# A change to a kernel

A Trainium2 kernel in raw Bass. Each change is traced through the code before it is run; then its result is given, and at the end why.

## The inputs

From the reference program:

~~~python
kernel_name = 'mk_seq_preln_d1_jaxref_r4_84cfb2'
~~~

The reference program's inputs, by name, type and shape:

~~~text
L0_attn_x: float32 [16, 512, 256]
L0_attn_qkv_w: float32 [256, 768]
L0_attn_qkv_b: float32 [768]
L0_attn_proj_w: float32 [256, 256]
L0_attn_proj_b: float32 [256]
L0_attn_norm1_g: float32 [256]
L0_attn_norm1_b: float32 [256]
L0_attn_norm2_g: float32 [256]
L0_attn_norm2_b: float32 [256]
L0_attn_fc1_w: float32 [256, 1024]
L0_attn_fc1_b: float32 [1024]
L0_attn_fc2_w: float32 [1024, 256]
L0_attn_fc2_b: float32 [256]
L0_ffn_alpha: float32 []
L0_ffn_w_gate: float32 [256, 8]
L0_ffn_b_gate: float32 [8]
L0_ffn_W1m: float32 [256, 1024]
L0_ffn_b1m: float32 [1024]
L0_ffn_W2m: float32 [1024, 256]
L0_ffn_b2m: float32 [256]
L0_ffn_W1e: float32 [8, 256, 1024]
L0_ffn_b1e: float32 [8, 1024]
L0_ffn_W2e: float32 [8, 1024, 256]
L0_ffn_b2e: float32 [8, 256]
~~~

## The kernel

This version passes the check below. Parts that the changes do not touch are left out, as marked.

~~~python
from contextlib import ExitStack
import concourse.bass as bass
from concourse import mybir
P = 128
EPS = 1e-5
N_POOL = 23
class Plan:
    def __init__(self):
        self.ops, self.count, self.per, self.stage, self.final = [], {}, {}, None, {}
    def op(self, engine, kind, index, make, waits=(), dma=False, apart=False):
        if kind is not None:
            self.per[kind] = self.per.get(kind, 0) + (16 if dma else 1)
            assert (kind, index) not in self.count, (kind, index)
            self.count[(kind, index)] = self.per[kind]
        self.ops.append((self.stage, engine, kind, make, list(waits), 16 if dma else 1, apart))
    def emit(self, name, engine, sems, row_of, last=False):
        for stage, eng, kind, make, waits, amount, apart in self.ops:
            if eng != name or stage not in row_of:
                continue
            row = row_of[stage]
            least = {}
            for w in waits:
                key, back = w if isinstance(w[1], Back) else (w, Back(0))
                if back.runs < 0 and last:
                    continue
                for k in self.final[key[1]] if key[0] == "bank" else [key]:
                    at = (1 - back.runs) * self.per[k[0]] + self.count[k]
                    least[k[0]] = max(at, least.get(k[0], at))
            for k, at in least.items():
                engine.wait_ge(sems[k], row * self.per[k] + at)
            if apart:
                engine.sem_inc(self.idle, 1)
            made = make(engine, row)
            if kind is not None:
                made.then_inc(sems[kind], amount)
class Back:
    def __init__(self, runs):
        self.runs = runs
def before(kind, index):
    return ((kind, index), Back(1))
def beside(kind, index):
    return ((kind, index), Back(-1))
def build(nc, x, qkv_w, qkv_b, proj_w, proj_b, g1, b1, g2, b2, fc1_w, fc1_b, fc2_w, fc2_b,
          alpha, w_gate, b_gate, W1m, b1m, W2m, b2m, W1e, b1e, W2e, b2e, out):
    f32, f32r, u32 = mybir.dt.float32, mybir.dt.float32r, mybir.dt.uint32
    ALU, ACT, AX = mybir.AluOpType, mybir.ActivationFunctionType, mybir.AxisListType
    ROWS, T, D = x.shape
    HID = fc1_w.shape[1]
    E = w_gate.shape[1]
    KD, KH, NT = D // P, HID // P, T // P
    HD, RAD = 16, 7
    HS = 4
    QB = P // HS
    NB = T // QB
    KW = 48
    G = 2
    UB = NB // 2
    NP_ = UB // 2
    LEFT = 8
    ZW = LEFT + T + 26
    NCH = 3 * KH
    NX = 2 * KH
    RING = 4
    with ExitStack() as ctx:
        def sb(name, shape, dt=f32):
            return ctx.enter_context(nc.sbuf_tensor(name, shape, dt))
        def pair(name, shape):
            return [sb(f"{name}_hi", shape, f32r), sb(f"{name}_lo", shape, f32r)]
        wqkv = pair("wqkv", [P, KD, 3 * D])
        wproj = pair("wproj", [P, KD, D])
        wf1 = pair("wf1", [P, KD, HID])
        wf2 = pair("wf2", [P, KH, D])
        wm1 = pair("wm1", [P, KD, HID])
        wm2 = pair("wm2", [P, KH, D])
        CW = KD * P + D
        raw = sb("raw", [P, RING, CW])
# ... lines 77 to 89 left out
        pr = sb("pr", [P, 2, 2, G, 4, 64])
# ... lines 91 to 105 left out
        NSM = E * KH + 2 * KH + 2 * KD + 4 * KD
        small = sb("small", [NSM, P])
        smallT = sb("smallT", [P, NSM])
# ... lines 109 to 122 left out
        NR = 3 * E + 3
# ... lines 124 to 128 left out
        psB = ctx.enter_context(nc.psum_tensor("psB", [P, 4, 512], f32))
        psA = ctx.enter_context(nc.psum_tensor("psA", [P, 4, 512], f32))
# ... lines 131 to 136 left out
        op = p.op
        def three(eng, dst, a, b, start, stop):
            for n, (u, v) in enumerate(((0, 0), (0, 1), (1, 0))):
                last = eng.matmul(dst, a[u], b[v], start=start and n == 0, stop=stop and n == 2)
            return last
        freed = {b: None for b in range(4)}
        def use(bank, readers):
            freed[bank] = readers
        def bankwait(bank):
            return [(("bank", bank), Back(1))] if freed[bank] is None else list(freed[bank])
        def ffn_weights(n):
            s, e, m = n % RING, n // KH, n % KH
            def load1(sp, row, s=s, e=e, m=m):
                ex = regs[e]
                return sp.dma_start(raw[:, s, 0:KD * P].rearrange("p (k n) -> p k n", k=KD),
                                    W1e[bass.ds(ex, 1), :, m * P:(m + 1) * P].rearrange("a (k p) n -> p (a k) n", p=P))
            def load2(sp, row, s=s, e=e, m=m):
                ex = regs[e]
                return sp.dma_start(raw[:, s, KD * P:], W2e[bass.ds(ex, 1), m * P:(m + 1) * P, :].rearrange("a p n -> p (a n)"))
# ... lines 156 to 158 left out
        def ffn_split(n):
            s = n % RING
            free = ("down", KH + n - RING) if n >= RING else before("down", NCH - RING + n)
            op("act", "w_hi", n, lambda a, r, s=s: a.activation(wx[0][:, s, :], raw[:, s, :], ACT.Copy),
               [(f"raw{s}", (n, 1)), free])
            op("dve", "w_lo", n, lambda v, r, s=s: v.tensor_tensor(wx[1][:, s, :], raw[:, s, :], wx[0][:, s, :].bitcast(f32), ALU.subtract),
               [("w_hi", n)])
        def chunk_weights(m):
            if m < KH:
                return ([[w[:, k, m * P:(m + 1) * P] for w in wm1] for k in range(KD)], [w[:, m, :] for w in wm2])
            s = (m - KH) % RING
            return ([[w[:, s, k * P:(k + 1) * P] for w in wx] for k in range(KD)], [w[:, s, KD * P:] for w in wx])
        def h_split(kinds, m, pos, up_key, src, func, bias, h_free, t_free):
            op("act", kinds[0], m, lambda a, r: a.activation(hf[:, pos, :], src, func, bias=bias), [up_key] + t_free)
            op("act", kinds[1], m, lambda a, r: a.activation(hr[0][:, pos, :], hf[:, pos, :], ACT.Copy),
               [(kinds[0], m)] + h_free)
            op("dve", kinds[2], m, lambda v, r: v.tensor_tensor(hr[1][:, pos, :], hf[:, pos, :], hr[0][:, pos, :].bitcast(f32), ALU.subtract),
               [(kinds[1], m)])
        def ffn_up(m):
            w1, _ = chunk_weights(m)
            waits = [("z3_lo", 1)] if m == 0 else []
            if m >= KH:
                waits += [("w_lo", m - KH)]
            waits += [("gelu", m - 2)] if m >= 2 else [before("gelu", NCH - 2 + m)]
            def mm(pe, r, m=m):
                for k in range(KD):
                    last = three(pe, psB[:, m % 2, :], w1[k], [z[:, k, :] for z in z3], k == 0, k == KD - 1)
                return last
            op("pe", "up", m, mm, waits)
        SPLIT = 16
        order = [("f", m) for m in range(SPLIT)] + [("m", m) for m in range(KH)] + [("f", m) for m in range(SPLIT, NCH)]
        def ring_free(q):
            me = order[q][0]
            prev, m = order[q - 2]
            if me == "f" and prev == "f":
                return ([("down", m)], [("h_lo", m)]) if q >= 2 else ([before("down", m)], [before("h_lo", m)])
            if me == "m" and prev == "m":
                return [("mdown", m)], [("mh_lo", m)]
            if me == "m":
                return [before("down", m)], [before("h_lo", m)]
            own = order[q - 2 - KH][1]
            return [beside("mdown", m), ("down", own)], [beside("mh_lo", m), ("h_lo", own)]
        def ffn_hidden(m, q):
            if m < KH:
                bias = smallT[:, oM + m:oM + m + 1]
            else:
                bias = b1x[:, (m - KH) // KH, m % KH:m % KH + 1]
            h_free, t_free = ring_free(q)
            h_split(("gelu", "h_hi", "h_lo"), m, q % 2, ("up", m), psB[:, m % 2, :], ACT.Gelu_apprx_tanh, bias,
                    h_free, t_free + ([("b1x", 1)] if m == KH else []))
# ... lines 209 to 214 left out
            def mm(pe, r, j=j, m=m):
                for i in range(NT):
                    a = [h[:, q % 2, i * P:(i + 1) * P] for h in hr]
                    last = three(pe, psB[:, 2 + i // 2, (i % 2) * D:(i % 2 + 1) * D], a, w2,
                                 j == 0 and i % 2 == 0, j == KH - 1 and i % 2 == 1)
                return last
# ... lines 221 to 228 left out
        regs = {}
        def route_load():
            def load(sp, row):
                for e in range(2):
                    regs[e] = sp.value_load(idx[0:1, e:e + 1], min_val=0, max_val=E - 1)
            op("sp", None, None, lambda sp, row: load(sp, row), [("idx", 0)], apart=True)
        def route_bcast():
            b = 0
            def mm(pe, r):
                pe.matmul(psA[:, b, 0:NR], ones[:, :], rrow[:, :], start=True, stop=True)
                return pe.matmul(psA[0:E + 1, b, 256:256 + P], rrow[:, 2 * E:3 * E + 1], ones[:, :], start=True, stop=True)
# ... lines 240 to 244 left out
            for k in range(2):
# ... lines 246 to 249 left out
                op("dve", "b1x", k, lambda v, r, k=k: v.tensor_reduce(b1x[:, k, :], b1t[:, :, :], AX.X, ALU.add),
                   [("b1t", k), before("gelu", NCH - 1)])
        def route_bias():
            b = 1
            op("pe", "route2", 0, lambda pe, r: pe.matmul(psA[:, b, 0:D], cb[:, :], b2all[:, :], start=True, stop=True),
               [("cb", 0), ("bank", b)])
            op("dve", "acc0", 0, lambda v, r: v.tensor_tensor(
                acc[:, :, :], sx[:, :, :], psA[:, b, 0:D].unsqueeze(1).to_broadcast([P, NT, D]), ALU.add),
               [("route2", 0), before("store", 0), ("x2", 1)])
            use(b, [before("acc0", 0)])
        def stats(n, src, ready):
            for i in range(NT):
                op("dve", "st", (n, i), lambda v, r, i=i: v.bn_stats(st[:, i, :], src[:, i, :]),
                   (ready[i] if i < len(ready) else []) + ([("mv", (n - 1, i))] if n else [before("mv", (2, i))]))
                op("dve", "mv", (n, i), lambda v, r, i=i, n=n: v.bn_aggr(mv[:, n, i, :], st[:, i, :]),
                   [("st", (n, i))] + ([before("rp", (6, 8, 10)[n])] if i == 0 else []), apart=True)
        rp = [0]
        def pool_small(dst, a, b_, o, extra=()):
            n = rp[0]
            rp[0] += 1
            op("pool", "rp", n, lambda g, r: g.tensor_tensor(dst, a, b_, o),
               ([("rp", n - 1)] if n else []) + list(extra))
        def rstd(n, last_reader):
            var = mv[:, n, :, 1]
            pool_small(rs[:, 2 * n, :], var, epst[:, :], ALU.add, [("mv", (n, NT - 1))] + last_reader)
            pool_small(rs[:, 2 * n + 1, :], rs[:, 2 * n, :], mhalf[:, :], ALU.pow)
        epst = sb("epst", [P, NT])
        rn = sb("rn", [P, 3, NT])
        def norm1_stats():
            stats(0, xin, [[before("xload", 0)]])
            rstd(0, [before("y", NT - 1)])
            r0, v0 = rs[:, 1, :], mv[:, 0, :, 1]
            pool_small(rn[:, 0, :], v0, r0, ALU.mult)
            pool_small(rn[:, 0, :], rn[:, 0, :], r0, ALU.mult)
            pool_small(rn[:, 0, :], rn[:, 0, :], epst[:, :], ALU.add)
            pool_small(rn[:, 1, :], rn[:, 0, :], mhalf[:, :], ALU.pow)
            pool_small(rn[:, 2, :], rn[:, 1, :], r0, ALU.mult)
        def norm1_apply():
            for i in range(NT):
                op("dve", "z", (0, i), lambda v, r, i=i: v.tensor_scalar(
                    tm[:, i, :], xin[:, i, :], mv[:, 0, i, 0:1], rn[:, 2, i:i + 1], ALU.subtract, ALU.mult),
                   [("rp", 6), before("tr3", 1)] if i == 0 else [])
            for i in range(NT):
                op("dve", "y", i, lambda v, r, i=i: v.tensor_scalar(
                    y[:, i, :], xin[:, i, :], mv[:, 0, i, 0:1], rs[:, 1, i:i + 1], ALU.subtract, ALU.mult),
                   [before("sx", 0)] if i == 0 else [])
            op("pool", "yb", 0, lambda g, r: g.tensor_tensor(
                y[:, :, :], y[:, :, :], bproj[:, :].unsqueeze(1).to_broadcast([P, NT, D]), ALU.add), [("y", NT - 1)])
        def transposes(kind, c, bank, waits):
            def mm(pe, r):
                for i in range(NT):
                    last = pe.transpose(psA[:, bank, i * P:(i + 1) * P], tm[:, i, c * P:(c + 1) * P], ident[:, :])
                return last
            op("pe", kind, c, mm, waits + bankwait(bank))
        def split_T(kind, c, bank, src_key, gain, bias, dst, off, free, banks_reader):
            op("act", kind + "_f", c, lambda a, r: a.activation(zf[:, :], psA[:, bank, :], ACT.Identity, bias=bias, scale=gain),
               [src_key, banks_reader])
            use(bank, [(kind + "_f", c)])
            op("act", kind + "_hi", c, lambda a, r: a.activation(dst[0][:, c, off:off + T], zf[:, :], ACT.Copy),
               [(kind + "_f", c)] + free)
            op("dve", kind + "_lo", c, lambda v, r: v.tensor_tensor(
                dst[1][:, c, off:off + T], zf[:, :], dst[0][:, c, off:off + T].bitcast(f32), ALU.subtract),
               [(kind + "_hi", c)])
        def split_plain(kind, c, bank, src_key, dst, off, free, accum=None):
            op("act", kind + "_hi", c, lambda a, r: a.activation(dst[0][:, c, off:off + T], psA[:, bank, :], ACT.Identity, accum_out=accum)
               if accum is not None else a.activation(dst[0][:, c, off:off + T], psA[:, bank, :], ACT.Identity),
               [src_key] + free)
            op("dve", kind + "_lo", c, lambda v, r: v.tensor_tensor(
                dst[1][:, c, off:off + T], psA[:, bank, :], dst[0][:, c, off:off + T].bitcast(f32), ALU.subtract),
               [(kind + "_hi", c)])
            use(bank, [(kind + "_lo", c)])
        def tr1(c):
            transposes("tr1", c, 2 + c, [("z", (0, NT - 1))])
            zf_free = ("t1_lo", 0) if c else before("t2_lo", 1)
            split_T("t1", c, 2 + c, ("tr1", c), smallT[:, oG1 + c:oG1 + c + 1], smallT[:, oB1 + c:oB1 + c + 1],
                    zT, LEFT, [before("mup", KH - 1)], zf_free)
        def qk(c):
            for which, bank in ((1, 0), (0, 1)):
                col = which * D + c * P
                def mm(pe, r, bank=bank, col=col):
                    for k in range(KD):
                        last = three(pe, psA[:, bank, :], [w[:, k, col:col + P] for w in wqkv],
                                     [z[:, k, LEFT:LEFT + T] for z in zT], k == 0, k == KD - 1)
                    return last
                op("pe", "qk", (c, which), mm, [("t1_lo", 1)] + bankwait(bank))
                j = which * KD + c
                bias = smallT[:, oQK + j:oQK + j + 1]
# ... lines 337 to 357 left out
            use(1, [("qm", (2 * c + 1, HS - 1))])
        def values(n):
            bank = 2 + n % 2
            def mm(pe, r):
                for j in range(2):
                    base = LEFT - RAD + (4 * n + j) * QB
                    for k in range(KD):
                        last = three(pe, psA[:, bank, j * D:(j + 1) * D], [z[:, k, base:base + P] for z in zT],
                                     [w[:, k, 2 * D:] for w in wqkv], k == 0, k == KD - 1)
                return last
# ... lines 368 to 379 left out
        def place(j):
            return 2 * (j % 2) + j // 2
        def score(u, b0):
            th = u % 2
            for h in range(2):
                bank = b0 + h
                def mm(pe, r, h=h, bank=bank):
                    for j in range(4):
                        b = 4 * h + j
                        dst = psA[:, bank, 0:4 * G * KW].rearrange("p (g b k) -> p g b k", g=G, k=KW)[:, :, place(j), :]
                        last = pe.matmul(dst, qm[:, th, b, :], kb[:, th, b, :].rearrange("p (g k) -> p g k", g=G),
                                         start=True, stop=True)
                    return last
                op("pe", "score", (u, h), mm, [("qm", (u, HS - 1)), ("kb", (u, 1))] + bankwait(bank))
                op("dve", "masked", (u, h), lambda v, r, h=h, bank=bank: v.scalar_tensor_tensor(
                    pr[:, th, h, :, :, 0:KW].rearrange("p g b k -> p (g b) k"),
                    psA[:, bank, 0:4 * G * KW].rearrange("p (n k) -> p n k", k=KW), HD ** -0.5,
                    band[:, :].unsqueeze(1).to_broadcast([P, 4 * G, KW]), ALU.mult, ALU.add),
                   [("score", (u, h)), ("trp", (u - 2, 1)) if u >= 2 else before("trp", (u + 2, 1))])
                use(bank, [("masked", (u, h))])
        def softmax(u):
            th = u % 2
            s = pr[:, th, :, :, :, 0:KW].rearrange("p t g b k -> p (t g b) k")
            op("dve", "smax", u, lambda v, r: v.tensor_reduce(smax[:, th, :], s, AX.X, ALU.max), [("masked", (u, 1))])
            op("dve", "shift", u, lambda v, r: v.tensor_tensor(
                s, s, smax[:, th, :].unsqueeze(2).to_broadcast([P, UB * G, KW]), ALU.subtract), [("smax", u)])
            op("act", "exp", u, lambda a, r: a.activation(s, s, ACT.Exp), [("shift", u)])
            op("dve", "ssum", u, lambda v, r: v.tensor_reduce(ssum[:, th, :], s, AX.X, ALU.add), [("exp", u)])
            op("dve", "rinv", u, lambda v, r: v.reciprocal(
                rinv[:, u, :, :, :].rearrange("p t g b -> p (t g b)"), ssum[:, th, :]), [("ssum", u)])
        def probT(u, b0):
            th = u % 2
            for g in range(G):
                bank = b0 + g
                def mm(pe, r, g=g, bank=bank):
                    for j in range(NP_):
                        last = pe.transpose(psA[:, bank, j * P:(j + 1) * P], pr[:, th, j // 2, g, 2 * (j % 2):2 * (j % 2) + 2, :].rearrange("p b k -> p (b k)"), ident[:, :])
                    return last
                op("pe", "trp", (u, g), mm, [("exp", u)] + bankwait(bank))
                op("act", "pT", (u, g), lambda a, r, g=g, bank=bank: a.activation(
                    pT[:, g, :, :].rearrange("p j q -> p (j q)"), psA[:, bank, :], ACT.Copy),
                   [("trp", (u, g)), ("av", (u - 1, g)) if u else before("av", (3, g))])
                use(bank, [("pT", (u, g))])
        def attend(u, b0):
            c, th = divmod(u, 2)
            for g in range(G):
                bank = b0 + g
                def mm(pe, r, g=g, bank=bank):
                    for j in range(NP_):
                        last = pe.matmul(psA[:, bank, j * P:(j + 1) * P], pT[:, g, j, :],
                                         vb[:, th * NP_ + j, c * G + g, :], start=True, stop=True)
                    return last
# ... lines 432 to 443 left out
            for g in range(G):
                use(b0 + g, [("att", (u, HS - 1, P // QB - 1))])
        def attT(c, bank):
            transposes("trA", c, bank, [("att", (3, HS - 1, P // QB - 1))])
            split_plain("tA", c, bank, ("trA", c), zT, LEFT, [("val", NB // 4 - 1), ("qk", (1, 0))])
        def project(b0):
            for h in range(2):
                bank = b0 + h
                def mm(pe, r, h=h, bank=bank):
                    for j in range(2):
                        i = 2 * h + j
                        for k in range(KD):
                            last = three(pe, psA[:, bank, j * D:(j + 1) * D],
                                         [z[:, k, LEFT + i * P:LEFT + (i + 1) * P] for z in zT],
                                         [w[:, k, :] for w in wproj], k == 0, k == KD - 1)
                    return last
                op("pe", "proj", h, mm, [("tA_lo", 1)] + bankwait(bank))
                sl = y[:, 2 * h:2 * h + 2, :].rearrange("p i n -> p (i n)")
                op("dve", "x1", h, lambda v, r, bank=bank, sl=sl: v.tensor_tensor(sl, sl, psA[:, bank, :], ALU.add),
                   [("proj", h), ("yb", 0)])
                use(bank, [("x1", h)])
        def norm2():
            stats(1, y, [[("x1", 0)], [], [("x1", 1)], []])
            op("pool", "sx", 0, lambda g, r: g.tensor_tensor(sx[:, :, :], xin[:, :, :], y[:, :, :], ALU.add),
               [("x1", 1), before("acc0", 0)])
            rstd(1, [before("z", (1, NT - 1))])
            op("pool", "sxb", 0, lambda g, r: g.tensor_tensor(
                sx[:, :, :], sx[:, :, :], bfc2[:, :].unsqueeze(1).to_broadcast([P, NT, D]), ALU.add), [("sx", 0)])
            for i in range(NT):
                op("dve", "z", (1, i), lambda v, r, i=i: v.tensor_scalar(
                    tm[:, i, :], y[:, i, :], mv[:, 1, i, 0:1], rs[:, 3, i:i + 1], ALU.subtract, ALU.mult),
                   [("rp", 8), ("trA", 1)] if i == 0 else [])
        def tr2(c, bank):
            transposes("tr2", c, bank, [("z", (1, NT - 1))])
            split_T("t2", c, bank, ("tr2", c), smallT[:, oG2 + c:oG2 + c + 1], smallT[:, oB2 + c:oB2 + c + 1],
                    zT, LEFT, [("proj", 1)], ("t2_lo", 0) if c else ("t1_lo", 1))
        def mlp_up(m):
            def mm(pe, r):
                for k in range(KD):
                    last = three(pe, psA[:, m % 2, :], [w[:, k, m * P:(m + 1) * P] for w in wf1],
                                 [z[:, k, LEFT:LEFT + T] for z in zT], k == 0, k == KD - 1)
                return last
            op("pe", "mup", m, mm, [("t2_lo", 1)] + bankwait(m % 2))
            use(m % 2, [("mgelu", m)])
        def mlp_hidden(m, q):
            h_free, t_free = ring_free(q)
            h_split(("mgelu", "mh_hi", "mh_lo"), m, q % 2, ("mup", m), psA[:, m % 2, :], ACT.Gelu,
                    smallT[:, oF + m:oF + m + 1], h_free, t_free)
        def mlp_down(m, q):
            def mm(pe, r):
                for i in range(NT):
                    a = [h[:, q % 2, i * P:(i + 1) * P] for h in hr]
                    last = three(pe, psA[:, 2 + i // 2, (i % 2) * D:(i % 2 + 1) * D], a, [w[:, m, :] for w in wf2],
                                 m == 0 and i % 2 == 0, m == KH - 1 and i % 2 == 1)
                return last
            op("pe", "mdown", m, mm, [("mh_lo", m)] + (bankwait(2) + bankwait(3) if m == 0 else []))
            if m == KH - 1:
                for h in range(2):
                    sl = sx[:, 2 * h:2 * h + 2, :].rearrange("p i n -> p (i n)")
                    op("dve", "x2", h, lambda v, r, h=h, sl=sl: v.tensor_tensor(sl, sl, psA[:, 2 + h, :], ALU.add),
                       [("mdown", KH - 1), ("sxb", 0)])
                    use(2 + h, [("x2", h)])
        def norm3():
            stats(2, sx, [[("x2", 0)], [], [("x2", 1)], []])
            rstd(2, [before("z", (2, NT - 1))])
            for i in range(NT):
                op("dve", "z", (2, i), lambda v, r, i=i: v.tensor_scalar(
                    tm[:, i, :], sx[:, i, :], mv[:, 2, i, 0:1], rs[:, 5, i:i + 1], ALU.subtract, ALU.mult),
                   [("rp", 10), ("tr2", 1)] if i == 0 else [])
        def tr3(c, bank):
            transposes("tr3", c, bank, [("z", (2, NT - 1))])
            split_plain("z3", c, bank, ("tr3", c), z3, 0, [before("up", NCH - 1), before("router", 0)], msum[:, c:c + 1])
        def router(bank):
            def mm(pe, r):
                for k in range(KD):
                    last = pe.matmul(psA[0:1, bank, 0:E], msum[:, k:k + 1], wg[:, k, :], start=k == 0, stop=k == KD - 1)
                return last
            op("pe", "router", 0, mm, [("z3_hi", 1)] + bankwait(bank))
            use(bank, [("lg", 0)])
            op("dve", "lg", 0, lambda v, r: v.scalar_tensor_tensor(
                lg[:, :], psA[0:1, bank, 0:E], 1.0 / T, bg[:, :], ALU.mult, ALU.add), [("router", 0)])
            op("dve", "m8", 0, lambda v, r: v.max(m8[:, :], lg[:, :]), [("lg", 0)], apart=True)
            op("dve", "idx", 0, lambda v, r: v.max_index(idx[:, :], m8[:, :], lg[:, :]), [("m8", 0), before(f"raw{RING - 1}", (NX - 1, 1))], apart=True)
            op("dve", "tw", 0, lambda v, r: v.tensor_tensor(tw[:, 0:1], m8[:, 0:1], m8[:, 1:2], ALU.subtract), [("m8", 0)])
            op("act", "tanh", 0, lambda a, r: a.activation(tw[:, 1:2], tw[:, 0:1], ACT.Tanh, scale=0.5), [("tw", 0)])
            op("dve", "idf", 0, lambda v, r: v.tensor_copy(idf[:, :], idx[:, 0:2]), [("idx", 0)])
            for k in range(2):
                op("dve", "rrow", k, lambda v, r, k=k: v.tensor_scalar(
                    rrow[:, k * E:(k + 1) * E], iota[:, :], idf[:, k:k + 1], None, ALU.is_equal),
                   [("idf", 0), before("route1", 0)])
            for k in range(2):
                op("dve", "rrow", 2 + k, lambda v, r, k=k: v.tensor_scalar(
                    tw[:, 2 + k:3 + k], tw[:, 1:2], 0.5 - k, 0.5, ALU.mult, ALU.add), [("tanh", 0)])
            op("dve", "rrow", 4, lambda v, r: v.tensor_scalar(
                rrow[:, 3 * E + 1:3 * E + 3], tw[:, 2:4], al[:, 1:2], None, ALU.mult), [("rrow", 3)])
            op("dve", "rrow", 5, lambda v, r: v.tensor_scalar(
                rrow[:, 2 * E:3 * E], rrow[:, 0:E], rrow[:, 3 * E + 1:3 * E + 2], None, ALU.mult), [("rrow", 4)])
            op("dve", "rrow", 6, lambda v, r: v.scalar_tensor_tensor(
                rrow[:, 2 * E:3 * E], rrow[:, E:2 * E], rrow[:, 3 * E + 2:3 * E + 3], rrow[:, 2 * E:3 * E], ALU.mult, ALU.add),
               [("rrow", 5)])
        def both(f, *args):
            return lambda: [f(*a) for a in args]
        steps = {
            -1: [route_load, norm1_stats],
            0: [norm1_apply],
            1: [route_bcast, both(tr1, (0,), (1,))],
            2: [route_bias, both(qk, (0,))],
            3: [both(values, (0,), (1,))],
            4: [both(score, (0, 0)), both(values, (2,), (3,))],
            5: [both(softmax, (0,)), both(score, (1, 0)), both(softmax, (1,)), both(qk, (1,))],
            6: [both(probT, (0, 0))],
            7: [both(attend, (0, 2)), both(score, (2, 0)), both(softmax, (2,))],
            8: [both(probT, (1, 0)), both(score, (3, 0)), both(softmax, (3,))],
            9: [both(attend, (1, 2)), both(probT, (2, 0))],
            10: [both(attend, (2, 2)), both(probT, (3, 0))],
            11: [both(attend, (3, 2))],
            12: [both(attT, (0, 0), (1, 1)), both(project, (2,))],
            13: [norm2],
            14: [both(tr2, (0, 0), (1, 1))],
            25: [norm3],
            31: [both(tr3, (0, 0), (1, 1))],
            32: [both(router, (2,))],
        }
        route_steps = (route_load, route_bcast, route_bias)
        def run_steps(s):
            for f in steps.get(s, ()):
                p.stage = "route" if f in route_steps else "attn"
                f()
        run_steps(-1)
        loads = 0
        for q in range(len(order) + 2):
            if q < len(order):
                kind, m = order[q]
                if kind == "f":
                    p.stage = "ffn"
                    while loads < NX and loads < m + RING + 1:
                        ffn_weights(loads)
                        loads += 1
                    if 3 <= m < 3 + RING:
                        ffn_split(m - 3)
                    if RING <= m - KH + 1 < NX:
                        ffn_split(m - KH + 1)
                    ffn_up(m)
# ... lines 587 to 589 left out
            if q >= 2:
                kind, m = order[q - 2]
                p.stage = "ffn" if kind == "f" else "attn"
                (ffn_down if kind == "f" else mlp_down)(m, q - 2)
            if q < len(order):
                kind, m = order[q]
                p.stage = "ffn" if kind == "f" else "attn"
                (ffn_hidden if kind == "f" else mlp_hidden)(m, q)
            if q == 26:
                p.stage = "attn"
                op("sp", "xload", 0, lambda sp, r: sp.dma_start(
                    xin[:, :, :], x[bass.ds((r + 1) % ROWS, 1), :, :].rearrange("a (i p) n -> p (a i) n", p=P)),
                   [("sx", 0)], dma=True)
            run_steps(q)
        p.stage = "ffn"
        op("sp", "store", 0, lambda sp, r: sp.dma_start(
            out[bass.ds(r, 1), :, :].rearrange("a (i p) n -> p (a i) n", p=P), acc[:, :, :]), [("acc", (2, 1))], dma=True)
        p.final = freed
        sems = {k: ctx.enter_context(nc.semaphore(f"s_{k}")) for k in p.per}
        start = {k: ctx.enter_context(nc.semaphore(f"c_{k}")) for k in
                 ("x", "small", "rows", "pool", "dve", "smallT", "smallP", "hi", "lo", *[f"raw{s}" for s in range(RING)])}
        p.idle = ctx.enter_context(nc.semaphore("c_idle"))
        pieces = []
        qkv_v = qkv_w.rearrange("(k p) n -> p k n", p=P)
        for k in range(KD):
            for h in range(2):
                c = slice(h * 3 * D // 2, (h + 1) * 3 * D // 2)
                pieces.append((qkv_v[:, k, c], [w[:, k, c] for w in wqkv], None))
        pieces.append((proj_w.rearrange("(k p) n -> p k n", p=P), [w[:, :, :] for w in wproj], KD))
        def first_layer(w, dst):
            v = w.rearrange("(k p) n -> p k n", p=P)
            for k in range(KD):
                for h in range(HID // CW):
                    c = slice(h * CW, (h + 1) * CW)
                    pieces.append((v[:, k, c], [d[:, k, c] for d in dst], None))
        def second_layer(w, dst):
            v = w.rearrange("(m p) n -> p m n", p=P)
            n = CW // D
            for m in range(0, KH, n):
                pieces.append((v[:, m:m + n, :], [d[:, m:m + n, :] for d in dst], n))
        first_layer(fc1_w, wf1)
        second_layer(fc2_w, wf2)
        first_layer(W1m, wm1)
        second_layer(W2m, wm2)
        def raw_piece(n):
            _, dst, inner = pieces[n]
            width = 1
            for d in dst[0].shape[1:]:
                width *= d
            v = raw[:, n % RING, 0:width]
            return v.rearrange("p (k n) -> p k n", k=inner) if inner else v
        def prime(engine, name):
            for k in p.per:
                if any(o[1] == name and o[2] == k for o in p.ops):
                    engine.sem_inc(sems[k], p.per[k])
        def runs(engine, name):
            p.emit(name, engine, sems, {"attn": 0})
            with engine.Fori(0, ROWS - 1) as i:
                p.emit(name, engine, sems, {"route": i, "ffn": i, "attn": i + 1})
            p.emit(name, engine, sems, {"route": ROWS - 1, "ffn": ROWS - 1}, last=True)
        block = ctx.enter_context(nc.Block())
        @block.sync
        def _(sp):
            prime(sp, "sp")
            def piece(n):
                if n >= RING:
                    sp.wait_ge(start["lo"], n - RING + 1)
                sp.dma_start(raw_piece(n), pieces[n][0]).then_inc(start[f"raw{n % RING}"], 16)
            sp.dma_start(xin[:, :, :], x[0, :, :].rearrange("(i p) n -> p i n", p=P)).then_inc(start["x"], 16)
            rows = [(b1e.rearrange("e (c p) -> (e c) p", p=P), oE, E * KH), (b1m.rearrange("(c p) -> c p", p=P), oM, KH),
                    (fc1_b.rearrange("(c p) -> c p", p=P), oF, KH), (qkv_b.rearrange("(c p) -> c p", p=P)[0:2 * KD, :], oQK, 2 * KD),
                    (g1.rearrange("(c p) -> c p", p=P), oG1, KD), (b1.rearrange("(c p) -> c p", p=P), oB1, KD),
                    (g2.rearrange("(c p) -> c p", p=P), oG2, KD), (b2.rearrange("(c p) -> c p", p=P), oB2, KD)]
            for src, at, n in rows:
                sp.dma_start(small[at:at + n, :], src).then_inc(start["small"], 16)
            for n in range(RING):
                piece(n)
            one = lambda a: a.rearrange("(o n) -> o n", o=1)
            for src, dst in ((qkv_b[2 * D:3 * D], bv), (proj_b, bproj), (fc2_b, bfc2)):
                sp.dma_start(dst[:, :], one(src).to_broadcast([P, D])).then_inc(start["rows"], 16)
            sp.dma_start(b2all[0:E, :], b2e).then_inc(start["rows"], 16)
            sp.dma_start(b2all[E:E + 1, :], one(b2m)).then_inc(start["rows"], 16)
            sp.dma_start(wg[:, :, :], w_gate.rearrange("(k p) e -> p k e", p=P)).then_inc(start["rows"], 16)
            sp.dma_start(bg[:, :], one(b_gate)).then_inc(start["rows"], 16)
            sp.dma_start(al[:, 0:1], one(alpha)).then_inc(start["rows"], 16)
            for n in range(RING, len(pieces)):
                piece(n)
            sp.wait_ge(start["smallT"], 1)
            sp.wait_ge(start["lo"], len(pieces))
            runs(sp, "sp")
            sp.wait_ge(sems["store"], (ROWS + 1) * p.per["store"])
        @block.gpsimd
        def _(g):
            prime(g, "pool")
            n = 0
            def link(ins):
                nonlocal n
                n += 1
                ins.then_inc(start["pool"], 1)
                g.wait_ge(start["pool"], n)
            link(g.memset(ident[:, :], 0.0))
            link(g.affine_select(out=ident[:, :], in_=ident[:, :], compare_op=ALU.not_equal, fill=1.0, base=0,
                                 pattern=[[-1, P]], channel_multiplier=1))
            link(g.memset(epst[:, :], EPS))
            link(g.memset(mhalf[:, :], -0.5))
            link(g.memset(band[:, :], 0.0))
            for h in range(HS):
                v = band[QB * h:QB * h + QB, :]
                link(g.affine_select(out=v, in_=v, compare_op=ALU.is_ge, fill=-1e30, base=0, pattern=[[1, KW]], channel_multiplier=-1))
                link(g.affine_select(out=v, in_=v, compare_op=ALU.is_ge, fill=-1e30, base=2 * RAD, pattern=[[-1, KW]], channel_multiplier=1))
            link(g.memset(hmask[:, :], 1.0))
            for h in range(2):
                v = hmask[64 * h:64 * h + 64, :]
                link(g.affine_select(out=v, in_=v, compare_op=ALU.is_ge, fill=0.0, base=0, pattern=[[-HD, HS]], channel_multiplier=1))
                link(g.affine_select(out=v, in_=v, compare_op=ALU.is_ge, fill=0.0, base=HD - 1, pattern=[[HD, HS]], channel_multiplier=-1))
            link(g.memset(keep[:, :], 1.0))
            link(g.affine_select(out=keep[:, 0:1], in_=keep[:, 0:1], compare_op=ALU.is_ge, fill=0.0, base=-RAD, pattern=[[0, 1]], channel_multiplier=1))
            link(g.affine_select(out=keep[:, 2:3], in_=keep[:, 2:3], compare_op=ALU.is_ge, fill=0.0, base=64 + QB + RAD - 1, pattern=[[0, 1]], channel_multiplier=-1))
            link(g.memset(ones[:, :], 1.0))
            link(g.iota(iota[:, :], pattern=[[1, E]], base=0, channel_multiplier=0, allow_small_or_imprecise_dtypes=True))
            g.wait_ge(start["rows"], 16 * 8)
            runs(g, "pool")
            assert n == N_POOL, n
        @block.vector
        def _(v):
            prime(v, "dve")
            zeros = [kT[:, 0:LEFT], kT[:, LEFT + T:ZW], kb[:, :, :, :], pr[:, :, :, :, :, :], vb[:, :, :, :]]
            for z in zT:
                zeros += [z[:, :, 0:LEFT].bitcast(f32), z[:, :, LEFT + T:ZW].bitcast(f32)]
            for z in zeros:
                v.memset(z, 0.0).then_inc(start["dve"], 1)
            v.wait_ge(start["rows"], 16 * 8)
            v.tensor_scalar(rrow[:, 3 * E:3 * E + 1], al[:, 0:1], 0.1, 1.0, ALU.max, ALU.min).then_inc(start["dve"], 1)
            v.wait_ge(start["dve"], len(zeros) + 1)
            v.tensor_scalar(al[:, 1:2], rrow[:, 3 * E:3 * E + 1], -1.0, 1.0, ALU.mult, ALU.add).then_inc(start["dve"], 1)
            v.wait_ge(start["dve"], len(zeros) + 2)
            v.wait_ge(start["smallP"], 1)
            v.tensor_copy(smallT[:, :], psA[:, 0, 0:NSM]).then_inc(start["smallT"], 1)
            v.wait_ge(start["smallT"], 1)
            for n in range(len(pieces)):
                v.wait_ge(start["hi"], n + 1)
                v.tensor_tensor(pieces[n][1][1], raw_piece(n), pieces[n][1][0].bitcast(f32), ALU.subtract).then_inc(start["lo"], 1)
            v.wait_ge(start["x"], 16)
            v.wait_ge(start["pool"], N_POOL)
            runs(v, "dve")
        @block.scalar
        def _(a):
            prime(a, "act")
            for n in range(len(pieces)):
                a.wait_ge(start[f"raw{n % RING}"], 16 * (n // RING + 1))
                a.activation(pieces[n][1][0], raw_piece(n), ACT.Copy).then_inc(start["hi"], 1)
            a.wait_ge(start["smallT"], 1)
            a.wait_ge(start["dve"], len(zT) * 2 + 5)
            runs(a, "act")
        @block.tensor
        def _(pe):
            prime(pe, "pe")
            pe.wait_ge(start["small"], 16 * 8)
            pe.wait_ge(start["pool"], N_POOL)
            pe.transpose(psA[:, 0, 0:NSM], small[:, :], ident[0:NSM, 0:NSM]).then_inc(start["smallP"], 1)
            pe.wait_ge(start["smallT"], 1)
            pe.wait_ge(start["rows"], 16 * 8)
            pe.wait_ge(start["lo"], len(pieces))
            runs(pe, "pe")
_INS = ['L0_attn_x', 'L0_attn_qkv_w', 'L0_attn_qkv_b', 'L0_attn_proj_w', 'L0_attn_proj_b', 'L0_attn_norm1_g',
        'L0_attn_norm1_b', 'L0_attn_norm2_g', 'L0_attn_norm2_b', 'L0_attn_fc1_w', 'L0_attn_fc1_b', 'L0_attn_fc2_w',
        'L0_attn_fc2_b', 'L0_ffn_alpha', 'L0_ffn_w_gate', 'L0_ffn_b_gate', 'L0_ffn_W1m', 'L0_ffn_b1m', 'L0_ffn_W2m',
        'L0_ffn_b2m', 'L0_ffn_W1e', 'L0_ffn_b1e', 'L0_ffn_W2e', 'L0_ffn_b2e']
def kernel(**inputs):
# ... lines 759 to 763 left out
    for name in _INS:
# ... lines 765 to 768 left out
        args.append(nc.dram_tensor("in_" + name, a.shape, mybir.dt.from_np(a.dtype), kind="ExternalInput").ap())
    shape = arrays["in_L0_attn_x"].shape
    args.append(nc.dram_tensor("out_x", shape, mybir.dt.float32, kind="ExternalOutput").ap())
# ... lines 772 to 775 left out
~~~

## The check

Each version is built for the chip and then run in the instruction-level simulator with its race detector on. The run must end, and the outputs must be finite and agree with the reference within bounds. A version can fail by a data race, a semaphore race, a deadlock, NaN or inf, wrong values, a read of memory that it has not written, or a refusal by the build. The simulator fills memory that was never written with NaN and refuses most reads of bytes that still belong to an earlier tile.

## Change 1, to the kernel above

~~~diff
--- before.py
+++ after.py
@@ -185,7 +185,7 @@
                     last = three(pe, psB[:, m % 2, :], w1[k], [z[:, k, :] for z in z3], k == 0, k == KD - 1)
                 return last
             op("pe", "up", m, mm, waits)
-        SPLIT = 16
+        SPLIT = 20
         order = [("f", m) for m in range(SPLIT)] + [("m", m) for m in range(KH)] + [("f", m) for m in range(SPLIT, NCH)]
         def ring_free(q):
             me = order[q][0]
@@ -397,13 +397,18 @@
                     band[:, :].unsqueeze(1).to_broadcast([P, 4 * G, KW]), ALU.mult, ALU.add),
                    [("score", (u, h)), ("trp", (u - 2, 1)) if u >= 2 else before("trp", (u + 2, 1))])
                 use(bank, [("masked", (u, h))])
-        def softmax(u):
-            th = u % 2
-            s = pr[:, th, :, :, :, 0:KW].rearrange("p t g b k -> p (t g b) k")
+        def unit_scores(u):
+            return pr[:, u % 2, :, :, :, 0:KW].rearrange("p t g b k -> p (t g b) k")
+        def shift(u):
+            th, s = u % 2, unit_scores(u)
             op("dve", "smax", u, lambda v, r: v.tensor_reduce(smax[:, th, :], s, AX.X, ALU.max), [("masked", (u, 1))])
             op("dve", "shift", u, lambda v, r: v.tensor_tensor(
                 s, s, smax[:, th, :].unsqueeze(2).to_broadcast([P, UB * G, KW]), ALU.subtract), [("smax", u)])
+        def exp(u):
+            s = unit_scores(u)
             op("act", "exp", u, lambda a, r: a.activation(s, s, ACT.Exp), [("shift", u)])
+        def sums(u):
+            th, s = u % 2, unit_scores(u)
             op("dve", "ssum", u, lambda v, r: v.tensor_reduce(ssum[:, th, :], s, AX.X, ALU.add), [("exp", u)])
             op("dve", "rinv", u, lambda v, r: v.reciprocal(
                 rinv[:, u, :, :, :].rearrange("p t g b -> p (t g b)"), ssum[:, th, :]), [("ssum", u)])
@@ -462,13 +467,14 @@
                 op("dve", "x1", h, lambda v, r, bank=bank, sl=sl: v.tensor_tensor(sl, sl, psA[:, bank, :], ALU.add),
                    [("proj", h), ("yb", 0)])
                 use(bank, [("x1", h)])
-        def norm2():
+        def norm2_stats():
             stats(1, y, [[("x1", 0)], [], [("x1", 1)], []])
+            rstd(1, [before("z", (1, NT - 1))])
             op("pool", "sx", 0, lambda g, r: g.tensor_tensor(sx[:, :, :], xin[:, :, :], y[:, :, :], ALU.add),
                [("x1", 1), before("acc0", 0)])
-            rstd(1, [before("z", (1, NT - 1))])
             op("pool", "sxb", 0, lambda g, r: g.tensor_tensor(
                 sx[:, :, :], sx[:, :, :], bfc2[:, :].unsqueeze(1).to_broadcast([P, NT, D]), ALU.add), [("sx", 0)])
+        def norm2_apply():
             for i in range(NT):
                 op("dve", "z", (1, i), lambda v, r, i=i: v.tensor_scalar(
                     tm[:, i, :], y[:, i, :], mv[:, 1, i, 0:1], rs[:, 3, i:i + 1], ALU.subtract, ALU.mult),
@@ -503,9 +509,10 @@
                     op("dve", "x2", h, lambda v, r, h=h, sl=sl: v.tensor_tensor(sl, sl, psA[:, 2 + h, :], ALU.add),
                        [("mdown", KH - 1), ("sxb", 0)])
                     use(2 + h, [("x2", h)])
-        def norm3():
+        def norm3_stats():
             stats(2, sx, [[("x2", 0)], [], [("x2", 1)], []])
             rstd(2, [before("z", (2, NT - 1))])
+        def norm3_apply():
             for i in range(NT):
                 op("dve", "z", (2, i), lambda v, r, i=i: v.tensor_scalar(
                     tm[:, i, :], sx[:, i, :], mv[:, 2, i, 0:1], rs[:, 5, i:i + 1], ALU.subtract, ALU.mult),
@@ -541,33 +548,86 @@
             op("dve", "rrow", 6, lambda v, r: v.scalar_tensor_tensor(
                 rrow[:, 2 * E:3 * E], rrow[:, E:2 * E], rrow[:, 3 * E + 2:3 * E + 3], rrow[:, 2 * E:3 * E], ALU.mult, ALU.add),
                [("rrow", 5)])
+        pieces = []
+        qkv_v = qkv_w.rearrange("(k p) n -> p k n", p=P)
+        for k in range(KD):
+            for h in range(2):
+                c = slice(h * 3 * D // 2, (h + 1) * 3 * D // 2)
+                pieces.append((qkv_v[:, k, c], [w[:, k, c] for w in wqkv], None))
+        pieces.append((proj_w.rearrange("(k p) n -> p k n", p=P), [w[:, :, :] for w in wproj], KD))
+        def first_layer(w, dst):
+            v = w.rearrange("(k p) n -> p k n", p=P)
+            for k in range(KD):
+                for h in range(HID // CW):
+                    c = slice(h * CW, (h + 1) * CW)
+                    pieces.append((v[:, k, c], [d[:, k, c] for d in dst], None))
+        def second_layer(w, dst):
+            v = w.rearrange("(m p) n -> p m n", p=P)
+            n = CW // D
+            for m in range(0, KH, n):
+                pieces.append((v[:, m:m + n, :], [d[:, m:m + n, :] for d in dst], n))
+        first_layer(fc1_w, wf1)
+        second_layer(fc2_w, wf2)
+        first_layer(W1m, wm1)
+        second_layer(W2m, wm2)
+        def raw_piece(n):
+            _, dst, inner = pieces[n]
+            width = 1
+            for d in dst[0].shape[1:]:
+                width *= d
+            v = raw[:, n % RING, 0:width]
+            return v.rearrange("p (k n) -> p k n", k=inner) if inner else v
+        start_steps = []
+        def weights(a, b):
+            def f():
+                for n in range(a, b):
+                    s = n % RING
+                    _, dst, _ = pieces[n]
+                    op("sp", f"praw{s}", n, lambda sp, r, n=n: sp.dma_start(raw_piece(n), pieces[n][0]),
+                       [("p_lo", n - RING)] if n >= RING else [], dma=True)
+                    op("act", "p_hi", n, lambda a, r, n=n, dst=dst: a.activation(dst[0], raw_piece(n), ACT.Copy), [(f"praw{s}", n)])
+                    op("dve", "p_lo", n, lambda v, r, n=n, dst=dst: v.tensor_tensor(
+                        dst[1], raw_piece(n), dst[0].bitcast(f32), ALU.subtract), [("p_hi", n)])
+            start_steps.append(f)
+            return f
+        def ready(n):
+            def f():
+                op("pe", None, None, lambda pe, r: None, [("p_lo", n - 1)])
+            start_steps.append(f)
+            return f
         def both(f, *args):
             return lambda: [f(*a) for a in args]
         steps = {
-            -1: [route_load, norm1_stats],
-            0: [norm1_apply],
-            1: [route_bcast, both(tr1, (0,), (1,))],
-            2: [route_bias, both(qk, (0,))],
-            3: [both(values, (0,), (1,))],
-            4: [both(score, (0, 0)), both(values, (2,), (3,))],
-            5: [both(softmax, (0,)), both(score, (1, 0)), both(softmax, (1,)), both(qk, (1,))],
-            6: [both(probT, (0, 0))],
-            7: [both(attend, (0, 2)), both(score, (2, 0)), both(softmax, (2,))],
-            8: [both(probT, (1, 0)), both(score, (3, 0)), both(softmax, (3,))],
-            9: [both(attend, (1, 2)), both(probT, (2, 0))],
-            10: [both(attend, (2, 2)), both(probT, (3, 0))],
-            11: [both(attend, (3, 2))],
-            12: [both(attT, (0, 0), (1, 1)), both(project, (2,))],
-            13: [norm2],
-            14: [both(tr2, (0, 0), (1, 1))],
-            25: [norm3],
+            -1: [route_load, weights(0, 4), norm1_stats],
+            1: [route_bcast],
+            2: [norm1_apply, route_bias],
+            3: [both(tr1, (0,), (1,)), weights(4, 6)],
+            4: [ready(4), both(qk, (0,))],
+            5: [both(values, (0,), (1,)), weights(6, 8)],
+            6: [both(score, (0, 0)), both(values, (2,)), both(shift, (0,))],
+            7: [both(score, (1, 0)), both(values, (3,)), both(shift, (1,)), weights(8, 10)],
+            8: [both(exp, (0,), (1,)), both(qk, (1,)), both(sums, (0,))],
+            9: [both(probT, (0, 0)), both(sums, (1,))],
+            10: [both(attend, (0, 2)), both(probT, (1, 0)), both(score, (2, 0)), both(shift, (2,)), weights(10, 12)],
+            11: [both(attend, (1, 2)), both(score, (3, 0)), both(shift, (3,)), both(exp, (2,), (3,)), both(sums, (2,))],
+            12: [both(probT, (2, 0)), both(sums, (3,)), weights(12, 13)],
+            13: [both(attend, (2, 2)), both(probT, (3, 0))],
+            14: [both(attend, (3, 2))],
+            15: [both(attT, (0, 0), (1, 1))],
+            16: [ready(5), both(project, (2,)), norm2_stats],
+            18: [norm2_apply],
+            19: [both(tr2, (0, 0), (1, 1)), ready(13)],
+            22: [weights(13, 17)],
+            24: [weights(17, 21)],
+            28: [norm3_stats],
+            30: [norm3_apply],
             31: [both(tr3, (0, 0), (1, 1))],
             32: [both(router, (2,))],
         }
         route_steps = (route_load, route_bcast, route_bias)
         def run_steps(s):
             for f in steps.get(s, ()):
-                p.stage = "route" if f in route_steps else "attn"
+                p.stage = "route" if f in route_steps else "start" if f in start_steps else "attn"
                 f()
         run_steps(-1)
         loads = 0
@@ -601,49 +661,23 @@
                     xin[:, :, :], x[bass.ds((r + 1) % ROWS, 1), :, :].rearrange("a (i p) n -> p (a i) n", p=P)),
                    [("sx", 0)], dma=True)
             run_steps(q)
+        p.stage = "start"
+        for e in ("pe", "sp"):
+            op(e, None, None, lambda eng, r: None, [("p_lo", len(pieces) - 1)])
         p.stage = "ffn"
         op("sp", "store", 0, lambda sp, r: sp.dma_start(
             out[bass.ds(r, 1), :, :].rearrange("a (i p) n -> p (a i) n", p=P), acc[:, :, :]), [("acc", (2, 1))], dma=True)
         p.final = freed
         sems = {k: ctx.enter_context(nc.semaphore(f"s_{k}")) for k in p.per}
         start = {k: ctx.enter_context(nc.semaphore(f"c_{k}")) for k in
-                 ("x", "small", "rows", "pool", "dve", "smallT", "smallP", "hi", "lo", *[f"raw{s}" for s in range(RING)])}
+                 ("x", "small", "rows", "pool", "dve", "smallT", "smallP")}
         p.idle = ctx.enter_context(nc.semaphore("c_idle"))
-        pieces = []
-        qkv_v = qkv_w.rearrange("(k p) n -> p k n", p=P)
-        for k in range(KD):
-            for h in range(2):
-                c = slice(h * 3 * D // 2, (h + 1) * 3 * D // 2)
-                pieces.append((qkv_v[:, k, c], [w[:, k, c] for w in wqkv], None))
-        pieces.append((proj_w.rearrange("(k p) n -> p k n", p=P), [w[:, :, :] for w in wproj], KD))
-        def first_layer(w, dst):
-            v = w.rearrange("(k p) n -> p k n", p=P)
-            for k in range(KD):
-                for h in range(HID // CW):
-                    c = slice(h * CW, (h + 1) * CW)
-                    pieces.append((v[:, k, c], [d[:, k, c] for d in dst], None))
-        def second_layer(w, dst):
-            v = w.rearrange("(m p) n -> p m n", p=P)
-            n = CW // D
-            for m in range(0, KH, n):
-                pieces.append((v[:, m:m + n, :], [d[:, m:m + n, :] for d in dst], n))
-        first_layer(fc1_w, wf1)
-        second_layer(fc2_w, wf2)
-        first_layer(W1m, wm1)
-        second_layer(W2m, wm2)
-        def raw_piece(n):
-            _, dst, inner = pieces[n]
-            width = 1
-            for d in dst[0].shape[1:]:
-                width *= d
-            v = raw[:, n % RING, 0:width]
-            return v.rearrange("p (k n) -> p k n", k=inner) if inner else v
         def prime(engine, name):
             for k in p.per:
                 if any(o[1] == name and o[2] == k for o in p.ops):
                     engine.sem_inc(sems[k], p.per[k])
         def runs(engine, name):
-            p.emit(name, engine, sems, {"attn": 0})
+            p.emit(name, engine, sems, {"start": 0, "attn": 0})
             with engine.Fori(0, ROWS - 1) as i:
                 p.emit(name, engine, sems, {"route": i, "ffn": i, "attn": i + 1})
             p.emit(name, engine, sems, {"route": ROWS - 1, "ffn": ROWS - 1}, last=True)
@@ -651,10 +685,6 @@
         @block.sync
         def _(sp):
             prime(sp, "sp")
-            def piece(n):
-                if n >= RING:
-                    sp.wait_ge(start["lo"], n - RING + 1)
-                sp.dma_start(raw_piece(n), pieces[n][0]).then_inc(start[f"raw{n % RING}"], 16)
             sp.dma_start(xin[:, :, :], x[0, :, :].rearrange("(i p) n -> p i n", p=P)).then_inc(start["x"], 16)
             rows = [(b1e.rearrange("e (c p) -> (e c) p", p=P), oE, E * KH), (b1m.rearrange("(c p) -> c p", p=P), oM, KH),
                     (fc1_b.rearrange("(c p) -> c p", p=P), oF, KH), (qkv_b.rearrange("(c p) -> c p", p=P)[0:2 * KD, :], oQK, 2 * KD),
@@ -662,8 +692,6 @@
                     (g2.rearrange("(c p) -> c p", p=P), oG2, KD), (b2.rearrange("(c p) -> c p", p=P), oB2, KD)]
             for src, at, n in rows:
                 sp.dma_start(small[at:at + n, :], src).then_inc(start["small"], 16)
-            for n in range(RING):
-                piece(n)
             one = lambda a: a.rearrange("(o n) -> o n", o=1)
             for src, dst in ((qkv_b[2 * D:3 * D], bv), (proj_b, bproj), (fc2_b, bfc2)):
                 sp.dma_start(dst[:, :], one(src).to_broadcast([P, D])).then_inc(start["rows"], 16)
@@ -672,10 +700,7 @@
             sp.dma_start(wg[:, :, :], w_gate.rearrange("(k p) e -> p k e", p=P)).then_inc(start["rows"], 16)
             sp.dma_start(bg[:, :], one(b_gate)).then_inc(start["rows"], 16)
             sp.dma_start(al[:, 0:1], one(alpha)).then_inc(start["rows"], 16)
-            for n in range(RING, len(pieces)):
-                piece(n)
             sp.wait_ge(start["smallT"], 1)
-            sp.wait_ge(start["lo"], len(pieces))
             runs(sp, "sp")
             sp.wait_ge(sems["store"], (ROWS + 1) * p.per["store"])
         @block.gpsimd
@@ -726,18 +751,12 @@
             v.wait_ge(start["smallP"], 1)
             v.tensor_copy(smallT[:, :], psA[:, 0, 0:NSM]).then_inc(start["smallT"], 1)
             v.wait_ge(start["smallT"], 1)
-            for n in range(len(pieces)):
-                v.wait_ge(start["hi"], n + 1)
-                v.tensor_tensor(pieces[n][1][1], raw_piece(n), pieces[n][1][0].bitcast(f32), ALU.subtract).then_inc(start["lo"], 1)
             v.wait_ge(start["x"], 16)
             v.wait_ge(start["pool"], N_POOL)
             runs(v, "dve")
         @block.scalar
         def _(a):
             prime(a, "act")
-            for n in range(len(pieces)):
-                a.wait_ge(start[f"raw{n % RING}"], 16 * (n // RING + 1))
-                a.activation(pieces[n][1][0], raw_piece(n), ACT.Copy).then_inc(start["hi"], 1)
             a.wait_ge(start["smallT"], 1)
             a.wait_ge(start["dve"], len(zT) * 2 + 5)
             runs(a, "act")
@@ -749,7 +768,6 @@
             pe.transpose(psA[:, 0, 0:NSM], small[:, :], ident[0:NSM, 0:NSM]).then_inc(start["smallP"], 1)
             pe.wait_ge(start["smallT"], 1)
             pe.wait_ge(start["rows"], 16 * 8)
-            pe.wait_ge(start["lo"], len(pieces))
             runs(pe, "pe")
 _INS = ['L0_attn_x', 'L0_attn_qkv_w', 'L0_attn_qkv_b', 'L0_attn_proj_w', 'L0_attn_proj_b', 'L0_attn_norm1_g',
         'L0_attn_norm1_b', 'L0_attn_norm2_g', 'L0_attn_norm2_b', 'L0_attn_fc1_w', 'L0_attn_fc1_b', 'L0_attn_fc2_w',
~~~

### Trace

1. Hunks in order.
- `SPLIT` goes from 16 to 20. This moves the `m` chunks in `order` and `ring_free`.
- `softmax` becomes `shift`, `exp` and `sums`, over `pr`, `smax`, `ssum`, `rinv`.
- `norm2` is split, and its `rstd` moves ahead of `sx` on pool.
- `norm3` is split into `norm3_stats` and `norm3_apply`.
- `pieces` and `raw_piece` move up. `weights` and `ready` become ops on `praw0..3`, `p_hi`, `p_lo`.
- `steps` is rescheduled, and a stage "start" is added.
- pe and sp get a closing wait on `p_lo`. Semaphores `hi`, `lo`, `raw0..3` go from `start`.
- The prologue emits "start" with "attn".
- The old loading loops and waits go from sync, vector, scalar and tensor.

2. Sizes. `tr1` runs for c = 0 and 1, so KD = 2 and D = 256; CW = 2*128 + 256 = 512. Pieces number 4 (qkv) + 1 (proj) + 2*(2*HID/512 + HID/256) = 5 + HID/64. The schedule loads pieces 0 to 20, and the last wait names `len(pieces) - 1`. That wait needs a `p_lo` count for the last piece, so 21 pieces, HID = 1024, KH = 8, NCH = 24. The old schedule agrees: m7 stood at index 16 + 7 = 23, its down at q = 25, and `norm3` at 25.

3. New order. f0..f19 take q = 0..19, m0..m7 take q = 20..27, f20..f23 take q = 28..31. The main loop runs q = 0..33. `mlp_down` comes from `order[q - 2]`: m0 at q = 22, m6 at q = 28, m7 at q = 29.

4. `ring_free`. q = 20: `prev` is f18, so `before("down", 18)`. q = 22: m with m. q = 28: f with m6; own = order[26 - 8] = f18, giving `beside("mdown", 6)` and `("down", 18)`. q = 29: m7 and own f19. q = 30: f with f20. Both earlier users of each hidden slot are named at the change of kind, so this closes.

5. Piece loading. Can piece 4 overwrite raw slot 0 early? Its DMA has `[("p_lo", n - RING)]`, the subtract of piece 0, which itself waits on `("p_hi", n)`. Closed. Counts: `p_lo` has per = 21 and is primed to 21 by DVE, so piece n is awaited at 21 + n + 1. `praw0` has 6 pieces, is primed to 96, and piece 0 is awaited at 112. One DMA per slot is in flight, since piece n + 4 waits for the reader of piece n, so a multiple of 16 is unambiguous.

6. Weight users. `qk(0)` follows `ready(4)` on the same PE stream: qkv pieces 0..3. `project` follows `ready(5)`. fc1 and fc2 are pieces 5..12, and `ready(13)` at q = 19 precedes `mup` 0 at q = 20. The W1m and W2m pieces 13..20 are needed by ffn, emitted after the closing PE wait on piece 20. The closing sp wait also precedes any expert load into `raw`. Closed. The lambdas return None only where kind is None, so `then_inc` is not called.

7. Softmax split. `exp` waits `("shift", u)`, `sums` waits `("exp", u)`, and `probT` waits `("exp", u)`. `score(2)` waits `("trp", (0, 1))`, emitted at step 9. `probT(1, 0)` at step 10 waits on `("av", (0, g))`, from lines left out of `attend`, called just before in the same step. `probT(2)` at step 12 follows `attend(1)` at step 11. No printed wait points forward here.

8. `norm2`. Pool order is now rp 7, rp 8, `sx`, `sxb`. `rp` 7 waits `("mv", (1, 3))`, which follows `x1`. `z (1, i)` at step 18 waits rp 8; `tr2` is at 19, `mup` at 20. Closed.

9. `norm3`. Are its inputs produced before its reads on the same queue? `28: [norm3_stats]` calls `stats(2, sx, [[("x2", 0)], [], [("x2", 1)], []])`, so DVE receives `bn_stats` with a wait on `x2` 0. The producer of `x2` is appended under `if m == KH - 1:` in `mlp_down`, also on DVE. By step 3, q = 28 calls `mlp_down(6)`, which appends no `x2`; `mlp_down(7)` runs only at q = 29. `self.ops` thus holds DVE `st (2, 0)` before DVE `x2` 0, both in stage "attn".

10. Is that wait perhaps already met, or resolved to an earlier run? The key `("x2", 0)` is plain, so Back(0). per["x2"] = 2, `prime` sets the semaphore to 2, and count = 1. `least` is 1*2 + 1 = 3, with row 0 in the prologue: `wait_ge(x2, 3)`. Only the DVE `x2` 0 raises it from 2 to 3, and that instruction is later in the same DVE stream. `emit` walks `self.ops` in order and does no reordering. The Trainium skill says the VectorE queue is strict FIFO, so nothing passes the blocked instruction.

11. Does construction catch it? `emit` looks counts up after all ops are recorded, so `self.count[("x2", 0)]` exists and no KeyError arises. The assertion in `op` only rejects repeated keys. The build goes on.

12. Consequence in the run. In the first attention pass (row 0, before `Fori`), DVE stops at `x2 >= 3`. PE can issue `mdown` 7 only after `mh_lo` 7. That is a DVE op from `mlp_hidden(7)` at q = 27, before the block, so PE may finish its part. `x2` 0 still sits behind the wait, so `mv (2, i)`, rp 9, `z (2, i)` and `tr3` never come. PE, ACT, pool and sp then wait in turn.

13. Remaining places. `xload` at q = 26 waits `("sx", 0)`, emitted at step 16, so that is fine. `tr3` at 31 follows `norm3_apply` at 30. `route_bcast` at 1 and `route_bias` at 2 use banks 0 and 1 before `qk` at 4; part of `route_bcast` is left out. No race shows in the printed lines ahead of the block.

14. Weighing. The one certain fault is the DVE self-wait in the prologue: `norm3_stats` at 28 against `x2` at 29. It holds on every schedule and stops the run before any output row is stored. The forecast is a hang.

Verdict before the run: it deadlocks (chance of passing: 3 in 100).

### Result

The version deadlocked.

~~~text
DeadlockException: Deadlock detected!
simulate(): machine quiescent with 5 timeline(s) still parked — deadlock:
  Core 0: DVE waits for an instruction of its own.
  The program has branches, so an instruction said to be still to come may never run.
  Core 0: DVE is stuck at I-1213 (EventSemaphore, just before kernel.py:262): s_x2 (Sem169) is 2 and must be >= 3. DVE I-1237 (TensorTensor, kernel.py:509) would add 1, but comes 15 instructions after this wait, on the same engine; 3 more instructions would add to it.
  Core 0: SP is stuck at I-129 (EventSemaphore, just before kernel.py:233): s_idx (Sem176) is 1 and must be >= 2. DVE I-1259 (MaxIndex, kernel.py:533) would add 1, but comes 29 instructions after I-1213, where DVE is stuck; 1 more instruction would add to it.
  Core 0: ACT is stuck at I-2342 (EventSemaphore, just before kernel.py:314): s_tr3 (Sem170) is 2 and must be >= 3. PE I-3543 (Matmult, kernel.py:301) would add 1, but comes 4 instructions after I-3539, where PE is stuck; 3 more instructions would add to it.
  Core 0: PL is stuck at I-696 (EventSemaphore, just before kernel.py:270): s_mv (Sem107) is 20 and must be >= 24. DVE I-1218 (BNStatsAggregate, kernel.py:264) would add 1, but comes 3 instructions after I-1213, where DVE is stuck; 15 more instructions would add to it.
  Core 0: PE is stuck at I-3539 (EventSemaphore, just before kernel.py:301): s_z (Sem123) is 20 and must be >= 24. DVE I-1243 (TensorScalarPtr, kernel.py:517) would add 1, but comes 19 instructions after I-1213, where DVE is stuck; 15 more instructions would add to it.
~~~

## Trying a fix

Step 9 of the trace found this fault: DVE I-1213 waits for `s_x2` at 3, and DVE I-1237, the `x2` add, stands behind it. The repair must record `norm3_stats` after `mlp_down(7)`, which index 29 does before `run_steps(29)`; `SPLIT` stays 20.

~~~diff
--- before.py
+++ after.py
@@ -620,5 +620,5 @@
             22: [weights(13, 17)],
             24: [weights(17, 21)],
-            28: [norm3_stats],
+            29: [norm3_stats],
             30: [norm3_apply],
             31: [both(tr3, (0, 0), (1, 1))],
~~~

At index 29 `mlp_down(7)` records both `x2` ops before `run_steps(29)` records the statistics, so the DVE wait for 3 follows its producer. `norm3_apply` at 30 and `tr3` at 31 still come later. No buffer or count changes. The remaining risk is a fault in the loop, which the failed run never reached, or in left-out lines; the printed waits there all point backward, so passing is likely. Chance of passing: 90 in 100.

The patched version passed the check.

The pass confirms that recording `norm3_stats` at index 29 cures the fault; it was not run on a chip. `SPLIT = 20` and both halves of the split stay. The patch cuts the distance from `norm3_stats` to `norm3_apply` from two indices to one. "a fault in the loop, which the failed run never reached" is too wide: SP stood at the loop's first wait, on `s_idx`.

## Why change 1 failed

A plain wait on a count that the same engine raises needs its producer earlier in that engine's stream, so recorded first where both belong to one stage. Across stages the producer may be recorded later: `acc0` of stage "route" waits for `("x2", 1)`, which stage "attn", running a row ahead, has raised in an earlier pass. The rule comes from `emit`, which walks `self.ops` in order, and from the Trainium skill's PSUM page, by which VectorE queues are strict FIFO.

In the first kernel `SPLIT = 16` put `mlp_down(7)` at q = 25, called before `run_steps(25)` issued `norm3`.

A chip would hang too; its run is not shown.

The trace in hindsight. The forecast was right, and by the true cause. Steps 9 and 10 decided it, and the message confirms both. Step 12 also holds: PE stopped at `s_z`, past `mdown` 7, as predicted.

Step 2 inferred 21 pieces from the last index loaded, and HID = 1024 from it; the input list prints `L0_attn_fc1_w` as [256, 1024], and KH = 8 fits. Step 7 leaned on left-out lines of `attend`, and step 13 on those of `route_bcast`. The failed run showed that the piece loads, softmax split and `norm2` order do not hang in the first pass before `norm3`. The patched version passed the whole check, so the rescheduled loop with its route and ffn stages holds there as well.

To carry over. When a constant such as `SPLIT` shifts where ops are appended, recompute the q of each producer and of each fixed-step consumer. For a plain wait (neither `before` nor `beside`) on the same engine and in the same stage, the producer must be appended first.
